# A change to a kernel

A Trainium2 kernel in raw Bass. Each change is traced through the code before it is run; then its result is given, and at the end why.

## The inputs

From the reference program:

~~~python
kernel_name = 'mk_xattn_ffn_d1_seqx_r4_7cec41'
~~~

The reference program's inputs, by name, type and shape:

~~~text
x: float32 [32, 256, 256]
ctx_1024: float32 [32, 77, 256]
mask_BxS2_bk0: bool [32, 77]
L0_xattn_ln_x_g: float32 [256]
L0_xattn_ln_x_b: float32 [256]
L0_xattn_ln_l_g: float32 [256]
L0_xattn_ln_l_b: float32 [256]
L0_xattn_q_gamma: float32 [64]
L0_xattn_k_gamma: float32 [64]
L0_xattn_W_q: float32 [256, 256]
L0_xattn_W_kv: float32 [256, 512]
L0_xattn_W_out: float32 [256, 256]
L0_xattn_b_out: float32 [256]
L0_ffn_gate_weight: float32 [8, 256]
L0_ffn_gate_bias: float32 [8]
L0_ffn_up_weights: float32 [8, 128, 256]
L0_ffn_down_weights: float32 [8, 256, 128]
L0_ffn_shared_up_weight: float32 [512, 256]
L0_ffn_shared_down_weight: float32 [256, 512]
~~~

## The kernel

This version passes the check below. Parts that the changes do not touch are left out, as marked.

~~~python
from contextlib import ExitStack
import concourse.bass as bass
from concourse import mybir
F32 = mybir.dt.float32
F32R = mybir.dt.float32r
U8 = mybir.dt.uint8
ALU = mybir.AluOpType
ACT = mybir.ActivationFunctionType
AX_X = mybir.AxisListType.X
LN_EPS = 1e-5
RMS_EPS = 1e-8
MASKED = 3.0e38
ROUTED_SCALE = 2.5
DMA = 16
def build(nc, x, ctx_in, mask, g_x, b_x, g_l, b_l, q_gamma, k_gamma, w_q, w_kv, w_out, b_out,
          gate_t, gate_bias, up_t, down_t, out):
    B, S, D = x.shape
    C = ctx_in.shape[1]
    P = 128
    DH = q_gamma.shape[0]
    H = D // DH
    T = S // P
    FT = D // P
    KEYS = S + C
    CH = 3
    KC = KEYS // CH
    KPAD = KEYS + KEYS % 2
    E = gate_t.shape[1]
    F = up_t.shape[1] // P
    FS = F - E
    PAIRS = F // 2
    SP_PAIRS = FS // 2
    U = T * H
    G = E // 4
    assert KC * CH == KEYS and KC <= P and D == 256 and S == 256 and 2 * DH == P and FS == 4
    ACC = 1 + 2 * E
    with ExitStack() as stack:
        def sb(name, shape, dt=F32):
            return stack.enter_context(nc.sbuf_tensor(name, shape, dt))
        def sem(name):
            return stack.enter_context(nc.semaphore(name))
        ident = sb("ident", [P, P])
# ... lines 43 to 56 left out
        w_hi, w_lo = sb("w_hi", [P, FT, 4 * D], F32R), sb("w_lo", [P, FT, 4 * D], F32R)
# ... lines 58 to 64 left out
        x_res = sb("x_res", [P, T, D])
# ... lines 66 to 82 left out
        v_sb = sb("v_sb", [KC, CH, D])
# ... lines 84 to 86 left out
        neg_max = sb("neg_max", [P, U])
        probs = sb("probs", [P, U, KEYS])
        row_sum = sb("row_sum", [P, U])
        row_inv = sb("row_inv", [P, U])
        PT_RING = 3
        SCORE_RING = 4
        probs_t = sb("probs_t", [KC, PT_RING, CH * P])
        attn = sb("attn", [P, U, DH])
        at_hi, at_lo = sb("at_hi", [P, FT, S], F32R), sb("at_lo", [P, FT, S], F32R)
        x1 = sb("x1", [P, T, D])
        stats2 = sb("stats2", [P, T, 6])
# ... lines 98 to 128 left out
        HID_RING = 3
# ... lines 130 to 133 left out
        attn_ps = stack.enter_context(nc.psum_tensor("attn_ps", [P, 4, 512], F32))
        up_ps = stack.enter_context(nc.psum_tensor("up_ps", [P, 2, 512], F32))
        down_ps = stack.enter_context(nc.psum_tensor("down_ps", [P, 2, 512], F32))
# ... lines 137 to 141 left out
        w_hi_done, w_lo_done = sem("w_hi_done"), sem("w_lo_done")
        gamma_done, head_sel_done = sem("gamma_done"), sem("head_sel_done")
        lnt_ps, q_ps, kv_ps, qn_ps, kt_ps = sem("lnt_ps"), sem("q_ps"), sem("kv_ps"), sem("qn_ps"), sem("kt_ps")
        score_ps, pt_ps, pv_ps = sem("score_ps"), sem("pt_ps"), sem("pv_ps")
        at_ps, out_ps, x2t_ps, logit_ps = sem("at_ps"), sem("out_ps"), sem("x2t_ps"), sem("logit_ps")
        up_done, down_done = sem("up_done"), sem("down_done")
        ln_full_done = sem("ln_full_done")
        q_hi_done, q_sq_done = sem("q_hi_done"), sem("q_sq_done")
        k_sq_done, v_done, k_hi_done = sem("k_sq_done"), sem("v_done"), sem("k_hi_done")
        prob_done, pt_done = sem("prob_done"), sem("pt_done")
        at_hi_done, x2_hi_done, exp_neg_done = sem("at_hi_done"), sem("x2_hi_done"), sem("exp_neg_done")
        relu_done, relu2_done = sem("relu_done"), sem("relu2_done")
        ln1_step, var1_done, x_hat_done, mask_done = sem("ln1_step"), sem("var1_done"), sem("x_hat_done"), sem("mask_done")
# ... lines 155 to 157 left out
        row_inv_done, attn_done, at_lo_done, x1_done = sem("row_inv_done"), sem("attn_done"), sem("at_lo_done"), sem("x1_done")
# ... lines 159 to 161 left out
        rstd1_done, ln_lo_done, x_res_done = sem("rstd1_done"), sem("ln_lo_done"), sem("x_res_done")
        q_scale_done, k_scale_done, rstd2_done, hid_lo_done = sem("q_scale_done"), sem("k_scale_done"), sem("rstd2_done"), sem("hid_lo_done")
        PARTS = (slice(1, 3), slice(0, 1))
        LN1_STEPS = 2 * (T + 1)
        LN2_STEPS = 2 * T
        ROUTER_STEPS = 23
        block = stack.enter_context(nc.Block())
        def steps(step):
            for b in range(B):
                step(b, b > 0, b < B - 1)
        @block.sync
        def _(sp):
            def load(b, first):
                if not first:
                    sp.wait_ge(x_hat_done, b)
                    sp.wait_ge(x_res_done, b)
                    sp.wait_ge(mask_done, b)
                sp.dma_start(x_in[:], x[b].rearrange("(t p) d -> p t d", p=P)).then_inc(x_loaded, DMA)
                sp.dma_start(c_in[:], ctx_in[b]).then_inc(c_loaded, DMA)
                sp.dma_start(mask_in[:], mask[b].partition_broadcast(P)).then_inc(mask_loaded, DMA)
            def store(b):
                sp.wait_ge(acc_done, b * ACC + ACC)
                sp.dma_start(out[b].rearrange("(t p) d -> p t d", p=P), acc[:]).then_inc(stored, DMA)
# ... lines 185 to 191 left out
            load(1, False)
            def step(b, experts, following):
                if following and not (isinstance(b, int) and b == 0):
                    load(b + 1, False)
                if experts:
                    store(b - 1)
# ... lines 198 to 201 left out
        def _(pe):
            def split_product(out_ap, stationary, moving, first, last):
                (s_hi, s_lo), (m_hi, m_lo) = stationary, moving
                nc.tensor.matmul(out_ap, s_hi, m_hi, start=first, stop=False)
                nc.tensor.matmul(out_ap, s_hi, m_lo, start=False, stop=False)
                return nc.tensor.matmul(out_ap, s_lo, m_hi, start=False, stop=last)
            def transpose_ln(b, experts):
                pe.wait_ge(x_hat_done, b + 1)
                if not (isinstance(b, int) and b == 0) and not experts:
                    pe.wait_ge(q_lo_done, b)
                for ft in range(FT):
                    if experts:
                        pe.wait_ge(relu_done, (b - 2) * PAIRS + PAIRS - 1 + ft)
                    for t in range(T):
                        nc.tensor.transpose(up_ps[:, ft, t * P:(t + 1) * P], x_hat[:, t, ft * P:(ft + 1) * P], ident[:])
                    nc.tensor.transpose(up_ps[:, ft, S:KEYS], c_hat[:, ft * P:(ft + 1) * P],
                                        ident[0:C, 0:C]).then_inc(lnt_ps, 1)
            def project_q(b):
                for ft in range(FT):
                    for k in range(FT):
                        cols = slice(ft * P, (ft + 1) * P)
                        last = split_product(up_ps[:, 0, ft * S:(ft + 1) * S],
                                             (w_hi[:, k, cols], w_lo[:, k, cols]),
                                             (ln_hi[:, k, 0:S], ln_lo[:, k, 0:S]), k == 0, k == FT - 1)
                last.then_inc(q_ps, 1)
            def project_kv(b, c):
                if c == 1:
                    pe.wait_ge(ln_hi_done, (b + 1) * FT)
                    pe.wait_ge(ln_lo_done, (b + 1) * FT)
                if not (isinstance(b, int) and b == 0):
                    pe.wait_ge(pt_done, b * U - {1: 2, 2: 1, 0: 0}[c])
                rows = slice(c * KC, (c + 1) * KC)
                for k in range(FT):
                    last = split_product(attn_ps[0:KC, c, :], (ln_hi[:, k, rows], ln_lo[:, k, rows]),
                                         (w_hi[:, k, D:3 * D], w_lo[:, k, D:3 * D]), k == 0, k == FT - 1)
                last.then_inc(kv_ps, 1)
            def sum_q_squares(b, first):
                pe.wait_ge(q_sq_done, b + 1)
                if first:
                    pe.wait_ge(head_sel_done, 1)
                for t in range(T):
                    for ft in range(FT):
                        last = nc.tensor.matmul(attn_ps[:, 0, t * H + 2 * ft:t * H + 2 * ft + 2],
                                                q_sq[:, ft, t * P:(t + 1) * P], head_sel[:], start=True, stop=True)
                last.then_inc(qn_ps, 1)
            def transpose_k(b):
                for part in range(2):
                    pe.wait_ge(k_rms_done, b * 2 + part + 1)
                    if part == 0:
                        pe.wait_ge(v_done, b * 2 + 1)
                    for ft in range(FT):
                        for c in range(PARTS[part].start, PARTS[part].stop):
                            last = nc.tensor.transpose(attn_ps[:, 1 + ft, c * KC:(c + 1) * KC],
                                                       k_rms[:, c, ft * P:(ft + 1) * P], ident[0:KC, 0:KC])
                        if part == 1:
                            last.then_inc(kt_ps, 1)
            def score_pair(b, pair, experts):
                t, ft = divmod(pair, FT)
                u = 2 * pair
# ... lines 261 to 276 left out
                for i, rows in enumerate((low, high)):
                    nc.tensor.matmul(banks[i], q_lo[rows, ft, cols], k_hi[rows, ft, :], start=False,
                                     stop=True).then_inc(score_ps, 1)
            def transpose_probs(b, u):
                pe.wait_ge(prob_done, b * U + u + 1)
                if u < PT_RING:
                    pe.wait_ge(masked_done, b * U + SCORE_RING + u + 1)
                else:
                    pe.wait_ge(pt_done, b * U + u + 1 - PT_RING)
                for c in range(CH):
                    last = nc.tensor.transpose(attn_ps[0:KC, u % PT_RING, c * P:(c + 1) * P],
                                               probs[:, u, c * KC:(c + 1) * KC], ident[:])
                last.then_inc(pt_ps, 1)
            def probs_times_v(b, u, first):
                if u == 0:
                    pe.wait_ge(masked_done, b * U + U)
                    pe.wait_ge(v_done, b * 2 + 2)
                pe.wait_ge(pt_done, b * U + u + 1)
                h = u % H
                for c in range(CH):
                    last = nc.tensor.matmul(attn_ps[:, 3, u * DH:(u + 1) * DH],
                                            probs_t[:, u % PT_RING, c * P:(c + 1) * P],
                                            v_sb[:, c, h * DH:(h + 1) * DH], start=(c == 0), stop=(c == CH - 1))
                last.then_inc(pv_ps, 1)
            def transpose_attn(b, following):
                pe.wait_ge(attn_done, b + 1)
                if following:
                    pe.wait_ge(ln_full_done, (b + 2) * FT)
                else:
                    pe.wait_ge(relu_done, b * PAIRS)
                for ft in range(FT):
                    for t in range(T):
                        last = nc.tensor.transpose(up_ps[:, ft, t * P:(t + 1) * P],
                                                   attn[:, t * H + 2 * ft:t * H + 2 * ft + 2, :], ident[:])
                    last.then_inc(at_ps, 1)
            def project_out(b):
                pe.wait_ge(at_hi_done, (b + 1) * FT)
                pe.wait_ge(at_lo_done, (b + 1) * FT)
                for t in range(T):
                    for k in range(FT):
                        cols = slice(t * P, (t + 1) * P)
                        last = split_product(attn_ps[:, 3, t * D:(t + 1) * D], (at_hi[:, k, cols], at_lo[:, k, cols]),
                                             (w_hi[:, k, 3 * D:4 * D], w_lo[:, k, 3 * D:4 * D]), k == 0, k == FT - 1)
                last.then_inc(out_ps, 1)
            def transpose_x2(b):
                pe.wait_ge(x2_hat_done, b + 1)
                for ft, bank in enumerate((attn_ps[:, 3, 0:S], up_ps[:, 1, 0:S])):
                    for t in range(T):
                        last = nc.tensor.transpose(bank[:, t * P:(t + 1) * P], x2_hat[:, t, ft * P:(ft + 1) * P],
                                                   ident[:])
                    last.then_inc(x2t_ps, 1)
            def router(b):
                pe.wait_ge(x2_hi_done, (b + 1) * FT)
                pe.wait_ge(x2_lo_done, (b + 1) * FT)
                for t in range(T):
                    for k in range(FT):
                        rows = slice(t * P, (t + 1) * P)
                        nc.tensor.matmul(attn_ps[:, 3, 2 * t * E:2 * (t + 1) * E], x2_hi[:, k, rows],
                                         gate_parts[:, k, :], start=k == 0, stop=False)
                        last = nc.tensor.matmul(attn_ps[:, 3, 2 * t * E:(2 * t + 1) * E], x2_lo[:, k, rows],
                                                gate_parts[:, k, 0:E], start=False, stop=k == FT - 1)
                last.then_inc(logit_ps, 1)
            def up(b, p, first, following=True):
                if first and p == 0:
                    pe.wait_ge(w_lo_done, 3)
# ... lines 342 to 346 left out
                if p >= 2 or not first:
                    pe.wait_ge(relu_done, b * PAIRS + p - 1)
                for j in range(2):
                    for k in range(FT):
# ... lines 351 to 354 left out
            def hidden(f, t):
                cols = slice((f % 2) * S + t * P, (f % 2) * S + (t + 1) * P)
                slot = (f // 2) % HID_RING
                return hid_hi[:, slot, cols], hid_lo[:, slot, cols]
            def down_shared(b, t, first):
                if t == 0:
                    pe.wait_ge(hid_hi_done, b * PAIRS + SP_PAIRS)
                    pe.wait_ge(hid_lo_done, b * PAIRS + SP_PAIRS)
                    if not first:
                        pe.wait_ge(acc_done, b * ACC)
                for f in range(FS):
                    last = split_product(down_ps[:, 0, t * D:(t + 1) * D], hidden(f, t),
                                         (down_hi[:, f, :], down_lo[:, f, :]), f == 0, f == FS - 1)
                if t == T - 1:
                    last.then_inc(down_done, 1)
            def down_expert(b, e, first):
                f = FS + e
                pe.wait_ge(hid_hi_done, b * PAIRS + f // 2 + 1)
                pe.wait_ge(hid_lo_done, b * PAIRS + f // 2 + 1)
                if e > 0:
                    pe.wait_ge(acc_done, b * ACC + 2 * e - 1)
                elif not first:
                    pe.wait_ge(acc_done, b * ACC - 2)
                for t in range(T):
                    last = split_product(down_ps[:, (e + 1) % 2, t * D:(t + 1) * D], hidden(f, t),
                                         (down_hi[:, f, :], down_lo[:, f, :]), True, True)
                last.then_inc(down_done, 1)
            def step(b, experts, following):
                first = isinstance(b, int) and b == 0
                f, f_first = (b - 1, isinstance(b, int) and b == 1)
                def ffn(what, n):
                    if experts:
                        if what == "up":
                            up(f, n, f_first)
                        elif what == "shared":
                            down_shared(f, n, f_first)
                        else:
                            down_expert(f, n, f_first)
# ... lines 393 to 405 left out
                transpose_probs(b, 0)
                ffn("up", 3)
                transpose_probs(b, 1)
                probs_times_v(b, 0, first)
                ffn("down", 0)
                transpose_probs(b, 2)
                probs_times_v(b, 1, first)
                ffn("up", 4)
                transpose_probs(b, 3)
                probs_times_v(b, 2, first)
                ffn("down", 1)
                transpose_probs(b, 4)
                probs_times_v(b, 3, first)
                ffn("down", 2)
                transpose_probs(b, 5)
                ffn("up", 5)
                probs_times_v(b, 4, first)
                ffn("down", 3)
                if following:
                    transpose_ln(b + 1, experts)
                probs_times_v(b, 5, first)
                transpose_probs(b, 6)
                ffn("down", 4)
                transpose_probs(b, 7)
                ffn("down", 5)
                probs_times_v(b, 6, first)
                probs_times_v(b, 7, first)
                if following:
                    project_kv(b + 1, 1)
                transpose_attn(b, following)
                if following:
                    project_kv(b + 1, 2)
                project_out(b)
                if following:
                    project_kv(b + 1, 0)
                    project_q(b + 1)
# ... lines 442 to 468 left out
        def _(act):
            def split_hi(n, dst, src):
                nc.scalar.activation(dst, src, ACT.Copy).then_inc(w_hi_done, 1)
            def ln_full(b, first):
                if not first:
                    act.wait_ge(ln_hi_done, b * FT)
                    act.wait_ge(ln_lo_done, b * FT)
                for ft in range(FT):
                    act.wait_ge(lnt_ps, b * FT + ft + 1)
                    for k, cols in enumerate((slice(0, S), slice(S, KEYS))):
                        last = nc.scalar.activation(ln_t[:, ft, cols], up_ps[:, ft, cols], ACT.Identity,
                                                    bias=ln_b[:, k, ft:ft + 1], scale=ln_g[:, k, ft:ft + 1])
                    last.then_inc(ln_full_done, 1)
            def q_out(b, first):
                act.wait_ge(q_ps, b + 1)
                if not first:
                    act.wait_ge(score_ps, b * U)
                    act.wait_ge(qn_ps, b)
                qv = up_ps[:, 0, :].rearrange("p (f s) -> p f s", f=FT)
                nc.scalar.activation(q_hi[:], qv, ACT.Copy).then_inc(q_hi_done, 1)
                nc.scalar.activation(q_sq[:], qv, ACT.Square).then_inc(q_sq_done, 1)
            def k_squares(b, part, first):
                act.wait_ge(kv_ps, b * CH + 2 + part)
                if not first:
                    act.wait_ge(k_sum_done, b * 2)
                nc.scalar.activation(k_sq[:, PARTS[part], :], attn_ps[0:KC, PARTS[part], 0:D],
                                     ACT.Square).then_inc(k_sq_done, 1)
            def v_out(b, part, first):
                if not first:
                    act.wait_ge(pv_ps, b * U)
                nc.scalar.activation(v_sb[:, PARTS[part], :], attn_ps[0:KC, PARTS[part], D:2 * D],
                                     ACT.Copy).then_inc(v_done, 1)
            def k_high(b, first):
                for ft in range(FT):
                    act.wait_ge(kt_ps, b * FT + ft + 1)
                    if not first:
                        act.wait_ge(score_ps, b * U)
                    nc.scalar.activation(k_hi[:, ft, 0:KEYS], attn_ps[:, 1 + ft, 0:KEYS], ACT.Copy,
                                         scale=gam_qk[:]).then_inc(k_hi_done, 1)
            def softmax(b, u, first):
                act.wait_ge(neg_max_done, b * T + u // H + 1)
                if not first:
                    act.wait_ge(pt_ps, b * U - U + u + 1)
                    act.wait_ge(row_inv_done, b)
                nc.scalar.activation(probs[:, u, :], masked[:, u, :], ACT.Exp, bias=neg_max[:, u:u + 1],
                                     scale=q_scale[:, u:u + 1], accum_out=row_sum[:, u:u + 1]).then_inc(prob_done, 1)
            def pt_out(b, u, first):
                act.wait_ge(pt_ps, b * U + u + 1)
                if not first or u >= PT_RING:
                    act.wait_ge(pv_ps, b * U + u + 1 - PT_RING)
                nc.scalar.activation(probs_t[:, u % PT_RING, :], attn_ps[0:KC, u % PT_RING, 0:CH * P],
                                     ACT.Copy).then_inc(pt_done, 1)
            def attn_high(b, first):
                if not first:
                    act.wait_ge(out_ps, b)
                for ft in range(FT):
                    act.wait_ge(at_ps, b * FT + ft + 1)
                    nc.scalar.activation(at_hi[:, ft, :], up_ps[:, ft, 0:S], ACT.Copy).then_inc(at_hi_done, 1)
            def x2_high(b, first):
                if not first:
                    act.wait_ge(up_done, b * PAIRS)
                for ft, bank in enumerate((attn_ps[:, 3, 0:S], up_ps[:, 1, 0:S])):
                    act.wait_ge(x2t_ps, b * FT + ft + 1)
                    nc.scalar.activation(x2_hi[:, ft, :], bank, ACT.Copy).then_inc(x2_hi_done, 1)
            def router_exp(b, first):
                act.wait_ge(logits_done, b + 1)
                if not first:
                    act.wait_ge(router_step, (b - 1) * ROUTER_STEPS + 1)
                nc.scalar.activation(exp_neg[:], logits[:], ACT.Exp, scale=-1.0).then_inc(exp_neg_done, 1)
            def hidden(b, p, first):
                act.wait_ge(up_done, b * PAIRS + p + 1)
                nc.scalar.activation(relu_sb[:, p % 2, :], up_ps[:, p % 2, :], ACT.Relu).then_inc(relu_done, 1)
                act.wait_ge(relu_done, b * PAIRS + p + 1)
                if not first or p >= 2:
                    act.wait_ge(hid_hi_done, b * PAIRS + p - 1)
                    act.wait_ge(hid_lo_done, b * PAIRS + p - 1)
                nc.scalar.activation(relu2[:, p % 2, :], relu_sb[:, p % 2, :], ACT.Square).then_inc(relu2_done, 1)
            def step(b, experts, following):
# ... lines 547 to 577 left out
                    ln_full(b + 1, False)
                pt_out(b, 6, first)
                pt_out(b, 7, first)
                attn_high(b, first)
                if following:
                    for part in range(2):
                        k_squares(b + 1, part, False)
# ... lines 585 to 602 left out
        def _(dve):
            def carry(slot):
                nc.vector.memset(carrier[:, slot:slot + 1], 0.0)
            def layer_norm1(b, first):
# ... lines 607 to 615 left out
                dve.wait_ge(ln1_step, k + T + 1)
                nc.vector.tensor_scalar(mask_row[:, S:KEYS], mask_in[:], -1.0, MASKED, ALU.add, ALU.mult).then_inc(mask_done, 1)
                if first:
                    dve.wait_ge(zeroed, 1)
# ... lines 620 to 627 left out
            def normalize1(b, first):
                dve.wait_ge(rstd1_done, b + 1)
                if not first:
                    dve.wait_ge(lnt_ps, b * FT)
                for t in range(T):
                    nc.vector.tensor_scalar(x_hat[:, t, :], x_in[:, t, :], mv1[:, t, 0:1], rstd1[:, t:t + 1],
                                            ALU.subtract, ALU.mult)
                nc.vector.tensor_scalar(c_hat[:], c_in[:], mv1[0:C, T, 0:1], rstd1[0:C, T:T + 1],
                                        ALU.subtract, ALU.mult).then_inc(x_hat_done, 1)
            def ln_high(b, first):
                if not first:
                    dve.wait_ge(q_ps, b)
                for ft in range(FT):
                    dve.wait_ge(ln_full_done, b * FT + ft + 1)
                    nc.vector.tensor_copy(ln_hi[:, ft, :], ln_t[:, ft, :]).then_inc(ln_hi_done, 1)
            def q_low(b):
                dve.wait_ge(q_hi_done, b + 1)
                dve.wait_ge(q_sq_done, b + 1)
                nc.vector.tensor_tensor(q_lo[:], up_ps[:, 0, :].rearrange("p (f s) -> p f s", f=FT), q_hi[:],
                                        ALU.subtract).then_inc(q_lo_done, 1)
            def q_norms(b, first):
                dve.wait_ge(qn_ps, b + 1)
                if not first:
                    dve.wait_ge(q_scale_done, b)
                nc.vector.tensor_scalar(q_norm[:], attn_ps[:, 0, 0:U], DH * RMS_EPS * RMS_EPS, None,
                                        ALU.max).then_inc(q_norm_done, 1)
            def k_norms(b, part, first):
                cs = PARTS[part]
                cols = slice(cs.start * H, cs.stop * H)
                dve.wait_ge(k_sq_done, b * 2 + part + 1)
                nc.vector.tensor_reduce(k_sum[:, cols], k_sq[:, cs, :].rearrange("p c (h d) -> p (c h) d", d=DH), AX_X,
                                        ALU.add).then_inc(k_sum_done, 1)
                dve.wait_ge(k_sum_done, b * 2 + part + 1)
                if not first:
                    dve.wait_ge(k_scale_done, b * 2)
                nc.vector.tensor_scalar(k_norm[:, cols], k_sum[:, cols], 1.0 / DH, RMS_EPS * RMS_EPS, ALU.mult,
                                        ALU.max).then_inc(k_norm_done, 1)
            def k_normalize(b, part, first):
                cs = PARTS[part]
                n = cs.stop - cs.start
                dve.wait_ge(k_scale_done, b * 2 + part + 1)
                dve.wait_ge(v_done, b * 2 + part + 1)
                if not first:
                    dve.wait_ge(kt_ps, b * FT)
                nc.vector.tensor_tensor(
                    k_rms[:, cs, :].rearrange("p c (h d) -> p c h d", d=DH),
                    attn_ps[0:KC, cs, 0:D].rearrange("p c (h d) -> p c h d", d=DH),
                    k_scale[:, cs.start * H:cs.stop * H].rearrange("p (c h) -> p c h", c=n).unsqueeze(3)
                    .to_broadcast([KC, n, H, DH]), ALU.mult).then_inc(k_rms_done, 1)
            def k_low(b, ft):
                dve.wait_ge(k_hi_done, b * FT + ft + 1)
                nc.vector.scalar_tensor_tensor(k_lo[:, ft, 0:KEYS], attn_ps[:, 1 + ft, 0:KEYS], gam_qk[:],
                                               k_hi[:, ft, 0:KEYS], ALU.mult, ALU.subtract).then_inc(k_lo_done, 1)
            def mask_scores(b, u, first):
                if u % 2 == 0:
                    dve.wait_ge(score_ps, b * U + u + 2)
                    if not first:
                        dve.wait_ge(prob_done, b * U - U + u + 2)
                    if u == 0:
                        dve.wait_ge(mask_done, b + 1)
                    carry(1 + u // 2)
                nc.vector.tensor_tensor_reduce(masked[:, u, :], attn_ps[:, u % SCORE_RING, 0:KEYS], mask_row[:], 1.0, -MASKED,
                                               ALU.add, ALU.max, row_max[:, u:u + 1]).then_inc(masked_done, 1)
            def negate_max(b, t):
                cols = slice(t * H, (t + 1) * H)
                dve.wait_ge(masked_done, b * U + (t + 1) * H)
                dve.wait_ge(q_scale_done, b + 1)
                nc.vector.scalar_tensor_tensor(neg_max[:, cols], row_max[:, cols], -1.0, q_scale[:, cols],
                                               ALU.mult, ALU.mult).then_inc(neg_max_done, 1)
            def invert_sums(b):
                dve.wait_ge(prob_done, b * U + U)
                nc.vector.reciprocal(row_inv[:], row_sum[:]).then_inc(row_inv_done, 1)
            def attn_out(b, first):
                dve.wait_ge(row_inv_done, b + 1)
                dve.wait_ge(pv_ps, b * U + U)
                if not first:
                    dve.wait_ge(at_ps, b * FT)
                nc.vector.tensor_tensor(attn[:], attn_ps[:, 3, :].rearrange("p (u d) -> p u d", d=DH),
                                        row_inv[:].unsqueeze(2).to_broadcast([P, U, DH]), ALU.mult).then_inc(attn_done, 1)
            def attn_low(b):
                for ft in range(FT):
                    dve.wait_ge(at_hi_done, b * FT + ft + 1)
                    nc.vector.tensor_tensor(at_lo[:, ft, :], up_ps[:, ft, 0:S], at_hi[:, ft, :],
                                            ALU.subtract).then_inc(at_lo_done, 1)
            def layer_norm2(b, first):
                k = b * LN2_STEPS
                dve.wait_ge(out_ps, b + 1)
                dve.wait_ge(x_res_done, b + 1)
                nc.vector.tensor_tensor(x1[:], attn_ps[:, 3, :].rearrange("p (t d) -> p t d", d=D), x_res[:],
                                        ALU.add).then_inc(x1_done, 1)
                dve.wait_ge(x1_done, b + 1)
                for t in range(T):
                    nc.vector.bn_stats(stats2[:, t, :], x1[:, t, :]).then_inc(ln2_step, 1)
                dve.wait_ge(ln2_step, k + T)
                carry(0)
                for t in range(T):
                    nc.vector.bn_aggr(mv2[:, t, :], stats2[:, t, :]).then_inc(ln2_step, 1)
                dve.wait_ge(ln2_step, k + LN2_STEPS)
                if not first:
                    dve.wait_ge(rstd2_done, b)
                nc.vector.tensor_scalar(var2[:], mv2[:, :, 1], LN_EPS, None, ALU.add).then_inc(var2_done, 1)
            def normalize2(b, first):
                dve.wait_ge(rstd2_done, b + 1)
                if not first:
                    dve.wait_ge(x2t_ps, b * FT)
                for t in range(T):
                    last = nc.vector.tensor_scalar(x2_hat[:, t, :], x1[:, t, :], mv2[:, t, 0:1], rstd2[:, t:t + 1],
                                                   ALU.subtract, ALU.mult)
                last.then_inc(x2_hat_done, 1)
            def x2_low(b):
                for ft, bank in enumerate((attn_ps[:, 3, 0:S], up_ps[:, 1, 0:S])):
                    dve.wait_ge(x2_hi_done, b * FT + ft + 1)
                    nc.vector.tensor_tensor(x2_lo[:, ft, :], bank, x2_hi[:, ft, :],
                                            ALU.subtract).then_inc(x2_lo_done, 1)
            def route(b, *levels):
                for level in levels:
                    route_level(b, level)
            def route_level(b, level):
# ... lines 746 to 749 left out
                if level == 0:
                    dve.wait_ge(logit_ps, b + 1)
                elif level == 1:
                    dve.wait_ge(exp_neg_done, b + 1)
# ... lines 754 to 760 left out
                elif level == 2:
                    nc.vector.reciprocal(score[:], sig_den[:]).then_inc(router_step, 1)
                elif level == 3:
                    nc.vector.tensor_tensor(biased[:], score[:], gbias[:].unsqueeze(1).to_broadcast([P, T, E]),
# ... lines 765 to 810 left out
            def hidden_high(b, p, first):
                dve.wait_ge(relu2_done, b * PAIRS + p + 1)
                used = {0: -4, 1: -2, 2: 0, 3: 1, 4: 1, 5: 3}[p]
                if p >= HID_RING or not first:
                    dve.wait_ge(down_done, b * (E + 1) + used)
                nc.vector.tensor_copy(hid_hi[:, p % HID_RING, :], relu2[:, p % 2, :]).then_inc(hid_hi_done, 1)
            def add_shared(b, first):
                dve.wait_ge(down_done, b * (E + 1) + 1)
                if not first:
                    dve.wait_ge(stored, b * DMA)
                nc.vector.tensor_tensor(acc[:], down_ps[:, 0, :].rearrange("p (t d) -> p t d", d=D), x1[:],
                                        ALU.add).then_inc(acc_done, 1)
            def add_expert(b, e):
                dve.wait_ge(down_done, b * (E + 1) + e + 2)
                if e == 0:
                    dve.wait_ge(router_step, b * ROUTER_STEPS + ROUTER_STEPS)
                for t in range(T):
                    dve.wait_ge(acc_done, b * ACC + (2 * e + t if e else 1))
                    nc.vector.scalar_tensor_tensor(acc[:, t, :], down_ps[:, (e + 1) % 2, t * D:(t + 1) * D],
                                                   route_w[:, t, e:e + 1], acc[:, t, :], ALU.mult,
                                                   ALU.add).then_inc(acc_done, 1)
            def split_lo(dst, src, hi):
                nc.vector.tensor_tensor(dst, src, hi, ALU.subtract).then_inc(w_lo_done, 1)
            def step(b, experts, following):
                first = isinstance(b, int) and b == 0
                f, f_first = b - 1, isinstance(b, int) and b == 1
                def high(p):
                    if experts:
                        hidden_high(f, p, f_first)
                def add(e):
                    if experts:
                        add_expert(f, e)
                def routing(*levels):
                    if experts:
                        route(f, *levels)
# ... lines 846 to 878 left out
                routing(17)
                high(3)
                routing(18)
                add(0)
                if following:
                    normalize1(b + 1, False)
                add(1)
# ... lines 886 to 888 left out
                add(3)
                if following:
                    ln_high(b + 1, False)
                invert_sums(b)
                add(4)
                attn_out(b, first)
                add(5)
                attn_low(b)
                if following:
                    k_norms(b + 1, 0, False)
                layer_norm2(b, first)
# ... lines 900 to 916 left out
            dve.wait_ge(vectors_in, 10 * DMA)
            nc.vector.tensor_tensor(gam_qk[:], gam_q[:], gam_k[:], ALU.mult).then_inc(gamma_done, 1)
            normalize1(0, True)
            dve.wait_ge(w_hi_done, 1)
# ... lines 921 to 949 left out
            def inverse_root(dst, src, done):
                nc.gpsimd.tensor_tensor(dst, src, minus_half[0:src.shape[0], 0:src.shape[1]], ALU.pow).then_inc(done, 1)
            def rstd_first(b, first):
                pool.wait_ge(var1_done, b + 1)
                if not first:
                    pool.wait_ge(x_hat_done, b)
                inverse_root(rstd1[:], var1[:], rstd1_done)
            def ln_low(b):
                for ft in range(FT):
                    pool.wait_ge(ln_hi_done, b * FT + ft + 1)
                    nc.gpsimd.tensor_tensor(ln_lo[:, ft, :], ln_t[:, ft, :], ln_hi[:, ft, :],
                                            ALU.subtract).then_inc(ln_lo_done, 1)
            def residual(b, first):
                pool.wait_ge(x_loaded, b * DMA + DMA)
                if not first:
                    pool.wait_ge(x1_done, b)
                nc.gpsimd.tensor_tensor(x_res[:], x_in[:], bout_row[:].unsqueeze(1).to_broadcast([P, T, D]),
                                        ALU.add).then_inc(x_res_done, 1)
            def q_scales(b, first):
                pool.wait_ge(q_norm_done, b + 1)
                if not first:
                    pool.wait_ge(prob_done, b * U)
                inverse_root(q_scale[:], q_norm[:], q_scale_done)
            def k_scales(b, part, first):
                cols = slice(PARTS[part].start * H, PARTS[part].stop * H)
                pool.wait_ge(k_norm_done, b * 2 + part + 1)
                if not first:
                    pool.wait_ge(k_rms_done, b * 2)
                inverse_root(k_scale[:, cols], k_norm[:, cols], k_scale_done)
            def rstd_second(b, first):
                pool.wait_ge(var2_done, b + 1)
                if not first:
                    pool.wait_ge(x2_hat_done, b)
                inverse_root(rstd2[:], var2[:], rstd2_done)
            def hidden_low(b, p):
                pool.wait_ge(hid_hi_done, b * PAIRS + p + 1)
                nc.gpsimd.tensor_tensor(hid_lo[:, p % HID_RING, :], relu2[:, p % 2, :], hid_hi[:, p % HID_RING, :],
                                        ALU.subtract).then_inc(hid_lo_done, 1)
            def step(b, experts, following):
                first = isinstance(b, int) and b == 0
                def low(p):
                    if experts:
                        hidden_low(b - 1, p)
# ... lines 993 to 1034 left out
_INS = ["x", "ctx", "mask", "g_x", "b_x", "g_l", "b_l", "q_gamma", "k_gamma", "w_q", "w_kv", "w_out", "b_out",
        "gate_t", "gate_bias", "up_t", "down_t"]
def kernel(x, ctx_1024, mask_BxS2_bk0, L0_xattn_ln_x_g, L0_xattn_ln_x_b, L0_xattn_ln_l_g, L0_xattn_ln_l_b,
# ... lines 1038 to 1055 left out
    for name, a in zip(_INS, given):
        a = np.ascontiguousarray(a)
        arrays[f"in_{name}"] = a
        args.append(nc.dram_tensor(f"in_{name}", a.shape, mybir.dt.from_np(a.dtype), kind="ExternalInput").ap())
    out = nc.dram_tensor("out", x.shape, mybir.dt.float32, kind="ExternalOutput").ap()
# ... lines 1061 to 1064 left out
~~~

## The check

Each version is built for the chip and then run in the instruction-level simulator with its race detector on. The run must end, and the outputs must be finite and agree with the reference within bounds. A version can fail by a data race, a semaphore race, a deadlock, NaN or inf, wrong values, a read of memory that it has not written, or a refusal by the build. The simulator fills memory that was never written with NaN and refuses most reads of bytes that still belong to an earlier tile.

## Change 1, to the kernel above

~~~diff
--- before.py
+++ after.py
@@ -87,11 +87,13 @@
         neg_max = sb("neg_max", [P, U])
         probs = sb("probs", [P, U, KEYS])
         row_sum = sb("row_sum", [P, U])
-        row_inv = sb("row_inv", [P, U])
+        row_inv = sb("row_inv", [P, U, DH])
         PT_RING = 3
         SCORE_RING = 4
-        probs_t = sb("probs_t", [KC, PT_RING, CH * P])
-        attn = sb("attn", [P, U, DH])
+        PT_SB = 4
+        probs_t = sb("probs_t", [KC, PT_SB, CH * P])
+        inv_t = sb("inv_t", [P, FT, S])
+        attn = sb("attn", [P, FT, S])
         at_hi, at_lo = sb("at_hi", [P, FT, S], F32R), sb("at_lo", [P, FT, S], F32R)
         x1 = sb("x1", [P, T, D])
         stats2 = sb("stats2", [P, T, 6])
@@ -142,13 +144,13 @@
         w_hi_done, w_lo_done = sem("w_hi_done"), sem("w_lo_done")
         gamma_done, head_sel_done = sem("gamma_done"), sem("head_sel_done")
         lnt_ps, q_ps, kv_ps, qn_ps, kt_ps = sem("lnt_ps"), sem("q_ps"), sem("kv_ps"), sem("qn_ps"), sem("kt_ps")
-        score_ps, pt_ps, pv_ps = sem("score_ps"), sem("pt_ps"), sem("pv_ps")
-        at_ps, out_ps, x2t_ps, logit_ps = sem("at_ps"), sem("out_ps"), sem("x2t_ps"), sem("logit_ps")
+        score_ps, pt_ps, pv_ps, inv_ps = sem("score_ps"), sem("pt_ps"), sem("pv_ps"), sem("inv_ps")
+        out_ps, x2t_ps, logit_ps = sem("out_ps"), sem("x2t_ps"), sem("logit_ps")
         up_done, down_done = sem("up_done"), sem("down_done")
         ln_full_done = sem("ln_full_done")
         q_hi_done, q_sq_done = sem("q_hi_done"), sem("q_sq_done")
         k_sq_done, v_done, k_hi_done = sem("k_sq_done"), sem("v_done"), sem("k_hi_done")
-        prob_done, pt_done = sem("prob_done"), sem("pt_done")
+        prob_done, pt_done, inv_done = sem("prob_done"), sem("pt_done"), sem("inv_done")
         at_hi_done, x2_hi_done, exp_neg_done = sem("at_hi_done"), sem("x2_hi_done"), sem("exp_neg_done")
         relu_done, relu2_done = sem("relu_done"), sem("relu2_done")
         ln1_step, var1_done, x_hat_done, mask_done = sem("ln1_step"), sem("var1_done"), sem("x_hat_done"), sem("mask_done")
@@ -162,6 +164,7 @@
         rstd1_done, ln_lo_done, x_res_done = sem("rstd1_done"), sem("ln_lo_done"), sem("x_res_done")
         q_scale_done, k_scale_done, rstd2_done, hid_lo_done = sem("q_scale_done"), sem("k_scale_done"), sem("rstd2_done"), sem("hid_lo_done")
         PARTS = (slice(1, 3), slice(0, 1))
+        PV = U // 2
         LN1_STEPS = 2 * (T + 1)
         LN2_STEPS = 2 * T
         ROUTER_STEPS = 23
@@ -287,37 +290,45 @@
                     last = nc.tensor.transpose(attn_ps[0:KC, u % PT_RING, c * P:(c + 1) * P],
                                                probs[:, u, c * KC:(c + 1) * KC], ident[:])
                 last.then_inc(pt_ps, 1)
-            def probs_times_v(b, u, first):
-                if u == 0:
+            def probs_times_v(b, pair):
+                t, ft = divmod(pair, FT)
+                if pair == 0:
                     pe.wait_ge(masked_done, b * U + U)
                     pe.wait_ge(v_done, b * 2 + 2)
-                pe.wait_ge(pt_done, b * U + u + 1)
-                h = u % H
+                pe.wait_ge(pt_done, b * U + 2 * pair + 2)
+                cols = slice(ft * S + t * P, ft * S + (t + 1) * P)
                 for c in range(CH):
-                    last = nc.tensor.matmul(attn_ps[:, 3, u * DH:(u + 1) * DH],
-                                            probs_t[:, u % PT_RING, c * P:(c + 1) * P],
-                                            v_sb[:, c, h * DH:(h + 1) * DH], start=(c == 0), stop=(c == CH - 1))
+                    for i in range(2):
+                        h = 2 * ft + i
+                        last = nc.tensor.matmul(attn_ps[i * DH:(i + 1) * DH, 3, cols],
+                                                v_sb[:, c, h * DH:(h + 1) * DH],
+                                                probs_t[:, (2 * pair + i) % PT_SB, c * P:(c + 1) * P],
+                                                start=(c == 0), stop=(c == CH - 1))
                 last.then_inc(pv_ps, 1)
-            def transpose_attn(b, following):
-                pe.wait_ge(attn_done, b + 1)
+            def spread_inverse(b, t, following):
+                pe.wait_ge(row_inv_done, b * T + t + 1)
+                if following:
+                    pe.wait_ge(ln_full_done, (b + 1) * FT + 1)
+                else:
+                    pe.wait_ge(relu_done, b * PAIRS)
+                for ft in range(FT):
+                    u = t * H + 2 * ft
+                    last = nc.tensor.transpose(up_ps[:, 0, ft * S + t * P:ft * S + (t + 1) * P],
+                                               row_inv[:, u:u + 2, :], ident[:])
+                last.then_inc(inv_ps, 1)
+            def project_out(b, t, following):
                 if following:
                     pe.wait_ge(ln_full_done, (b + 2) * FT)
                 else:
                     pe.wait_ge(relu_done, b * PAIRS)
-                for ft in range(FT):
-                    for t in range(T):
-                        last = nc.tensor.transpose(up_ps[:, ft, t * P:(t + 1) * P],
-                                                   attn[:, t * H + 2 * ft:t * H + 2 * ft + 2, :], ident[:])
-                    last.then_inc(at_ps, 1)
-            def project_out(b):
-                pe.wait_ge(at_hi_done, (b + 1) * FT)
-                pe.wait_ge(at_lo_done, (b + 1) * FT)
-                for t in range(T):
-                    for k in range(FT):
-                        cols = slice(t * P, (t + 1) * P)
-                        last = split_product(attn_ps[:, 3, t * D:(t + 1) * D], (at_hi[:, k, cols], at_lo[:, k, cols]),
-                                             (w_hi[:, k, 3 * D:4 * D], w_lo[:, k, 3 * D:4 * D]), k == 0, k == FT - 1)
-                last.then_inc(out_ps, 1)
+                pe.wait_ge(at_hi_done, b * T + t + 1)
+                pe.wait_ge(at_lo_done, b * T + t + 1)
+                for k in range(FT):
+                    cols = slice(t * P, (t + 1) * P)
+                    last = split_product(up_ps[:, 1, t * D:(t + 1) * D], (at_hi[:, k, cols], at_lo[:, k, cols]),
+                                         (w_hi[:, k, 3 * D:4 * D], w_lo[:, k, 3 * D:4 * D]), k == 0, k == FT - 1)
+                if t == T - 1:
+                    last.then_inc(out_ps, 1)
             def transpose_x2(b):
                 pe.wait_ge(x2_hat_done, b + 1)
                 for ft, bank in enumerate((attn_ps[:, 3, 0:S], up_ps[:, 1, 0:S])):
@@ -406,36 +417,34 @@
                 transpose_probs(b, 0)
                 ffn("up", 3)
                 transpose_probs(b, 1)
-                probs_times_v(b, 0, first)
                 ffn("down", 0)
                 transpose_probs(b, 2)
-                probs_times_v(b, 1, first)
+                probs_times_v(b, 0)
                 ffn("up", 4)
                 transpose_probs(b, 3)
-                probs_times_v(b, 2, first)
                 ffn("down", 1)
                 transpose_probs(b, 4)
-                probs_times_v(b, 3, first)
+                probs_times_v(b, 1)
                 ffn("down", 2)
                 transpose_probs(b, 5)
                 ffn("up", 5)
-                probs_times_v(b, 4, first)
                 ffn("down", 3)
+                probs_times_v(b, 2)
                 if following:
                     transpose_ln(b + 1, experts)
-                probs_times_v(b, 5, first)
                 transpose_probs(b, 6)
                 ffn("down", 4)
                 transpose_probs(b, 7)
                 ffn("down", 5)
-                probs_times_v(b, 6, first)
-                probs_times_v(b, 7, first)
+                spread_inverse(b, 0, following)
+                spread_inverse(b, 1, following)
+                probs_times_v(b, 3)
                 if following:
                     project_kv(b + 1, 1)
-                transpose_attn(b, following)
+                project_out(b, 0, following)
                 if following:
                     project_kv(b + 1, 2)
-                project_out(b)
+                project_out(b, 1, following)
                 if following:
                     project_kv(b + 1, 0)
                     project_q(b + 1)
@@ -495,7 +504,7 @@
                                      ACT.Square).then_inc(k_sq_done, 1)
             def v_out(b, part, first):
                 if not first:
-                    act.wait_ge(pv_ps, b * U)
+                    act.wait_ge(pv_ps, b * PV)
                 nc.scalar.activation(v_sb[:, PARTS[part], :], attn_ps[0:KC, PARTS[part], D:2 * D],
                                      ACT.Copy).then_inc(v_done, 1)
             def k_high(b, first):
@@ -509,21 +518,28 @@
                 act.wait_ge(neg_max_done, b * T + u // H + 1)
                 if not first:
                     act.wait_ge(pt_ps, b * U - U + u + 1)
-                    act.wait_ge(row_inv_done, b)
+                    act.wait_ge(row_inv_done, b * T)
                 nc.scalar.activation(probs[:, u, :], masked[:, u, :], ACT.Exp, bias=neg_max[:, u:u + 1],
                                      scale=q_scale[:, u:u + 1], accum_out=row_sum[:, u:u + 1]).then_inc(prob_done, 1)
             def pt_out(b, u, first):
                 act.wait_ge(pt_ps, b * U + u + 1)
-                if not first or u >= PT_RING:
-                    act.wait_ge(pv_ps, b * U + u + 1 - PT_RING)
-                nc.scalar.activation(probs_t[:, u % PT_RING, :], attn_ps[0:KC, u % PT_RING, 0:CH * P],
+                if not first or u >= PT_SB:
+                    act.wait_ge(pv_ps, b * PV + (u - PT_SB) // 2 + 1)
+                nc.scalar.activation(probs_t[:, u % PT_SB, :], attn_ps[0:KC, u % PT_RING, 0:CH * P],
                                      ACT.Copy).then_inc(pt_done, 1)
-            def attn_high(b, first):
+            def inverse_out(b, t, first):
+                act.wait_ge(inv_ps, b * T + t + 1)
+                if not first:
+                    act.wait_ge(attn_done, b * T)
+                cols = slice(t * P, (t + 1) * P)
+                nc.scalar.activation(inv_t[:, :, cols], up_ps[:, 0, :].rearrange("p (f s) -> p f s", f=FT)[:, :, cols],
+                                     ACT.Copy).then_inc(inv_done, 1)
+            def attn_high(b, t, first):
+                act.wait_ge(attn_done, b * T + t + 1)
                 if not first:
                     act.wait_ge(out_ps, b)
-                for ft in range(FT):
-                    act.wait_ge(at_ps, b * FT + ft + 1)
-                    nc.scalar.activation(at_hi[:, ft, :], up_ps[:, ft, 0:S], ACT.Copy).then_inc(at_hi_done, 1)
+                cols = slice(t * P, (t + 1) * P)
+                nc.scalar.activation(at_hi[:, :, cols], attn[:, :, cols], ACT.Copy).then_inc(at_hi_done, 1)
             def x2_high(b, first):
                 if not first:
                     act.wait_ge(up_done, b * PAIRS)
@@ -578,7 +594,10 @@
                     ln_full(b + 1, False)
                 pt_out(b, 6, first)
                 pt_out(b, 7, first)
-                attn_high(b, first)
+                inverse_out(b, 0, first)
+                inverse_out(b, 1, first)
+                attn_high(b, 0, first)
+                attn_high(b, 1, first)
                 if following:
                     for part in range(2):
                         k_squares(b + 1, part, False)
@@ -694,26 +713,32 @@
                 dve.wait_ge(q_scale_done, b + 1)
                 nc.vector.scalar_tensor_tensor(neg_max[:, cols], row_max[:, cols], -1.0, q_scale[:, cols],
                                                ALU.mult, ALU.mult).then_inc(neg_max_done, 1)
-            def invert_sums(b):
-                dve.wait_ge(prob_done, b * U + U)
-                nc.vector.reciprocal(row_inv[:], row_sum[:]).then_inc(row_inv_done, 1)
-            def attn_out(b, first):
-                dve.wait_ge(row_inv_done, b + 1)
-                dve.wait_ge(pv_ps, b * U + U)
-                if not first:
-                    dve.wait_ge(at_ps, b * FT)
-                nc.vector.tensor_tensor(attn[:], attn_ps[:, 3, :].rearrange("p (u d) -> p u d", d=DH),
-                                        row_inv[:].unsqueeze(2).to_broadcast([P, U, DH]), ALU.mult).then_inc(attn_done, 1)
-            def attn_low(b):
-                for ft in range(FT):
-                    dve.wait_ge(at_hi_done, b * FT + ft + 1)
-                    nc.vector.tensor_tensor(at_lo[:, ft, :], up_ps[:, ft, 0:S], at_hi[:, ft, :],
-                                            ALU.subtract).then_inc(at_lo_done, 1)
+            def invert_sums(b, t, first):
+                cols = slice(t * H, (t + 1) * H)
+                dve.wait_ge(prob_done, b * U + (t + 1) * H)
+                if not first:
+                    dve.wait_ge(inv_ps, b * T)
+                nc.vector.reciprocal(row_inv[:, cols, :], row_sum[:, cols].unsqueeze(2)
+                                     .to_broadcast([P, H, DH])).then_inc(row_inv_done, 1)
+            def attn_out(b, t, first):
+                dve.wait_ge(inv_done, b * T + t + 1)
+                dve.wait_ge(pv_ps, b * PV + (t + 1) * FT)
+                if not first:
+                    dve.wait_ge(at_hi_done, b * T)
+                cols = slice(t * P, (t + 1) * P)
+                nc.vector.tensor_tensor(attn[:, :, cols],
+                                        attn_ps[:, 3, :].rearrange("p (f s) -> p f s", f=FT)[:, :, cols],
+                                        inv_t[:, :, cols], ALU.mult).then_inc(attn_done, 1)
+            def attn_low(b, t):
+                dve.wait_ge(at_hi_done, b * T + t + 1)
+                cols = slice(t * P, (t + 1) * P)
+                nc.vector.tensor_tensor(at_lo[:, :, cols], attn[:, :, cols], at_hi[:, :, cols],
+                                        ALU.subtract).then_inc(at_lo_done, 1)
             def layer_norm2(b, first):
                 k = b * LN2_STEPS
                 dve.wait_ge(out_ps, b + 1)
                 dve.wait_ge(x_res_done, b + 1)
-                nc.vector.tensor_tensor(x1[:], attn_ps[:, 3, :].rearrange("p (t d) -> p t d", d=D), x_res[:],
+                nc.vector.tensor_tensor(x1[:], up_ps[:, 1, :].rearrange("p (t d) -> p t d", d=D), x_res[:],
                                         ALU.add).then_inc(x1_done, 1)
                 dve.wait_ge(x1_done, b + 1)
                 for t in range(T):
@@ -879,6 +904,7 @@
                 routing(17)
                 high(3)
                 routing(18)
+                invert_sums(b, 0, first)
                 add(0)
                 if following:
                     normalize1(b + 1, False)
@@ -889,11 +915,13 @@
                 add(3)
                 if following:
                     ln_high(b + 1, False)
-                invert_sums(b)
+                invert_sums(b, 1, first)
                 add(4)
-                attn_out(b, first)
+                attn_out(b, 0, first)
                 add(5)
-                attn_low(b)
+                attn_out(b, 1, first)
+                attn_low(b, 0)
+                attn_low(b, 1)
                 if following:
                     k_norms(b + 1, 0, False)
                 layer_norm2(b, first)
~~~

### Trace

1. Hunks in order.
- Buffers: `row_inv` becomes [P, U, DH]; `probs_t` gets `PT_SB = 4` slots; new `inv_t` [P, FT, S]; `attn` becomes [P, FT, S].
- Semaphores: `at_ps` goes; `inv_ps` and `inv_done` come; `PV = U // 2`.
- PE `probs_times_v` works per pair, operands swapped, output in `attn_ps[i*DH:(i+1)*DH, 3, cols]`.
- PE `transpose_attn` is replaced by `spread_inverse`, which writes `up_ps[:, 0, ...]`; `project_out` runs per t and writes `up_ps[:, 1, ...]`.
- PE step is reordered.
- ACT: new thresholds in `v_out`, `softmax`, `pt_out`; new `inverse_out` reads `up_ps[:, 0]`; `attn_high` reads `attn` in SBUF.
- DVE: `invert_sums`, `attn_out`, `attn_low` run per t; `layer_norm2` reads `up_ps[:, 1]`; the step is reordered.

2. Constants. D = S = 256, P = 128, DH = 64, so H = 4, T = 2, FT = 2, U = 8, PV = 4. Parts of each `step` are left out, and nothing below rests on them.

3. Ring of `probs_t`. Pair p reads slots (2p) % 4 and (2p+1) % 4 after `pt_done >= 8b + 2p + 2`. `pt_out(u)` waits `pv_ps >= 4b + (u-4)//2 + 1`. For b = 1: u = 0, 1 give 3, which is pair 2 of batch 0, the last reader of slots 0 and 1; u = 2, 3 give 4; u = 4, 5 give 5, pair 0; u = 6, 7 give 6, pair 1. Each threshold names the last reader of the slot. `v_out` waits `pv_ps >= 4b`, the last `v_sb` read.

4. PV matmuls. lhsT `v_sb` is [KC, 64], rhs is [KC, 128], output is 64 partitions by 128 columns, starting at partition 0 or 64. Two groups are open in bank 3, both with `start=True`. The Trainium skill, PSUM — Partial Sum Buffer, states that the first matmul clears bits only in the quadrants it writes, so partitions 0-63 and 64-127 do not disturb each other. Columns are ft·256 + t·128: 0, 256, 128, 384 for pairs 0 to 3, matching the `(f s)` view in `attn_out`.

5. `spread_inverse` shape and values. `row_inv[:, u:u+2, :]` is [128, 2, 64], transposed to [128, 128], partition i·64+d holding the inverse sum of head 2ft+i, which matches the PV layout. `row_inv` is written by `invert_sums(b, t)` after `prob_done >= 8b + 4(t+1)`, and PE waits `row_inv_done >= 2b + t + 1`. The rewrite in the next batch waits `inv_ps >= 2b`. `softmax` waits `row_inv_done >= 2b` before rewriting `row_sum`. These counts agree.

6. Earlier readers of `up_ps[:, 0]`. With `following`, the wait is `ln_full_done >= 2(b+1) + 1`, the ft = 0 read of `ln_full(b+1)`. Otherwise `relu_done >= b * PAIRS` covers the last Relu read. That side closes.

7. Can ACT read bank 0 of `up_ps` while PE still writes it? `up_ps[:, 0, :]` is 512 fp32, one bank, on all 128 partitions. For b = 0, PE issues `spread_inverse(b, 0, following)`, writing columns 0:128 and 256:384 and raising `inv_ps` to 1. It then issues `spread_inverse(b, 1, following)`, writing columns 128:256 and 384:512. The second call waits on `row_inv_done >= 2` and `ln_full_done >= 3`. It has no wait on `inv_done`. ACT `inverse_out(b, 0, first)` waits only `inv_ps >= 1`, and its read of columns 0:128 and 256:384 is thereby released before the t = 1 transposes.

8. Does an indirect chain order them? ACT runs `pt_out(b, 7)` before `inverse_out(b, 0)`; that needs `pt_ps >= 8`, raised by `transpose_probs(b, 7)`, which precedes both spreads on PE. So ACT learns nothing of the second spread. In the other direction, `row_inv_done >= 2` comes from `invert_sums(b, 1)`, which precedes `attn_out(b, 0)` on DVE, the first waiter on `inv_done`; `ln_full(b+1)` precedes `inverse_out` on ACT. So PE learns nothing of the read. The TensorE write and the ScalarE read of one bank on the same quadrants are unordered in every batch. The columns are disjoint, but the same PSUM page of the Trainium skill states that two engines on one bank and quadrant collide whether or not they touch the same bytes. This is a bank conflict.

9. Bank 3 of `attn_ps`. `attn_out(b, 0)` waits `inv_done >= 1` and `pv_ps >= 0·4 + 1·2 = 2` for b = 0, then reads columns 0:128 and 256:384. PE `probs_times_v(b, 3)` writes columns 384:512 of bank 3, after both spreads, waiting only `pt_done >= 8`. Pair 2 is complete by then, since `inv_ps >= 1` follows it on PE. Pair 3 is issued after the instruction that raises `inv_ps` to 1, and carries no wait on `attn_done`. The DVE read and the pair 3 write of bank 3 are unordered: a second bank conflict. The old `attn_out` waited `pv_ps >= b*U + U`, the whole bank, and that wait was narrowed.

10. `up_ps[:, 1]` in `project_out`. It waits `ln_full_done >= 2(b+2)`, the ft = 1 read, and `at_hi_done`, `at_lo_done >= 2b + t + 1`. The t = 0 group stops before t = 1 starts, so the second `start` clears bits only. `layer_norm2` reads after `out_ps >= b + 1`, raised at t = 1. `transpose_x2` overwrites it after `x2_hat_done`, which follows `x1_done` on DVE. Its bank 3 write follows `attn_out` through the same chain.

11. `project_q(b+1)` overwrites `up_ps[:, 0]`. PE has waited `at_hi_done >= 2b + 2`, raised by `attn_high(b, 1)`, which waited `attn_done >= 2b + 2`, whose `attn_out` waited `inv_done >= 2b + 2`. Both `inverse_out` reads are thus complete. The removed `at_ps` wait in `attn_out` is replaced by `at_hi_done >= 2b`; `at_lo` reads of `attn` are covered through `layer_norm2`'s wait on `out_ps`.

12. Cycles. `pt_out(b, 6)` needs `pv_ps >= 4b + 2`, pair 1, issued early. `transpose_probs(b, 5)` needs `pt_done >= 8b + 3`, and pair 2 needs `8b + 6`, whose `pt_out(5)` needs pair 0 only. `invert_sums(b, 0)` needs four softmaxes; where they sit on ACT is left out. In the tail, spread, `inverse_out`, `attn_out`, `attn_high`, `attn_low`, `project_out` form a forward chain. No cycle appears in the printed lines.

13. Weighing. Shapes, values and ring counts hold. Two unordered same-bank pairs remain, both present from batch 0. The first met is `inverse_out(0, 0)` reading `up_ps` bank 0 against the transposes of `spread_inverse(0, 1)`; the second is `attn_out(0, 0)` against pair 3 in bank 3. The missing order holds on every schedule. The forecast is a data race, reported as a PSUM bank conflict.

Verdict before the run: it fails with a data race (chance of passing: 15 in 100).

### Result

The version failed with a data race.

~~~text
PsumBankConflict: PSUM bank conflict (core 0): PE WRITE(up_ps) and the earlier Activation READ(up_ps) both use PSUM bank 4, partitions 0-31, and nothing orders them: the earlier instruction is Activation instruction #37 and engine PE is only synchronized with Activation instructions through #34.
Prior Instruction I-12508 : ACT Activation wait:S[inv_ps]>=1 out=[dt.float32@inv_t_set:[[512, 128], [256, 2], [1, 128]]] in=[dt.float32@up_ps_set:[[1024, 128], [256, 2], [1, 128]], 0, 1, 0] func=ActivationFunctionType.Copy  update:S[inv_done]++1
Current Instruction I-476 :  PE Matmult wait:S[ln_full_done]>=3 out=[dt.float32@up_ps_set+128:[[1024, 128], [1, 128]]] in=[dt.float32@ident_set:[[128, 128], [1, 128]], dt.float32@row_inv_set+256:[[512, 128], [1, 128]]] start_tensor_calc=True stop_tensor_calc=True is_transpose=True tile_size=(128, 128) tile_position=(0, 0) 
~~~

## Trying a fix

Steps 7 and 8 found it: I-12508, released by `inv_ps` >= 1, is `inverse_out(0, 0)`; I-476, waiting `ln_full_done` >= 3, belongs to `spread_inverse(0, 1)`. Readers must await every write of their bank. Step 9's narrowed `pv_ps` wait is the same slip, mended alike.

~~~diff
--- before.py
+++ after.py
@@ -529,5 +529,5 @@
                                      ACT.Copy).then_inc(pt_done, 1)
             def inverse_out(b, t, first):
-                act.wait_ge(inv_ps, b * T + t + 1)
+                act.wait_ge(inv_ps, (b + 1) * T)
                 if not first:
                     act.wait_ge(attn_done, b * T)
@@ -723,5 +723,5 @@
             def attn_out(b, t, first):
                 dve.wait_ge(inv_done, b * T + t + 1)
-                dve.wait_ge(pv_ps, b * PV + (t + 1) * FT)
+                dve.wait_ge(pv_ps, (b + 1) * PV)
                 if not first:
                     dve.wait_ge(at_hi_done, b * T)
~~~

Both spreads now precede any `inverse_out` read, and all four pairs precede any `attn_out` read. No cycle is added: `spread_inverse(b, 1)` needs `row_inv_done` from before `attn_out`, and pair 3 needs `pt_done` from before `inverse_out`. The later writes of both banks already follow the reads by steps 10 and 11. A left-out wait that still counts a renumbered semaphore the old way, or a fault that shows only in later batches, is the remaining risk. Chance of passing: 83 in 100.

The patched version passed the check.

The run confirms that the two hunks together clear the reported conflict; the second was not tested alone, and the patched version was not run on a chip. The patch cures the fault but gives up reading one half before the other is written. "Readers must await every write of their bank" is too strong: `spread_inverse(b, 1)` could wait on `inv_done` instead, and pair 3 on `attn_done`.

## Why change 1 failed

The rule comes from the Trainium skill, PSUM — Partial Sum Buffer: two engines on one bank and quadrant collide even at disjoint columns. Before the change, `transpose_attn` gave each ft a bank of its own and counted `at_ps` per ft, and `attn_out` waited `b * U + U`, the whole of bank 3. A chip would be harmed whenever the two overlap: status 1004 and likely wrong reads (not run).

The trace in hindsight. The forecast was right; steps 7 and 8 decided it. The second conflict of step 9 was not reported, because the run stopped at the first. It follows from the code, and the patched version widens that wait as well, so no run shows it alone. Step 12 left the position of the softmaxes on ACT open; the patched version passed with `invert_sums` where the change put it, so no deadlock came of it in this run.

To carry over. When a PSUM producer and its evacuation are split into column halves with a semaphore count per half, check whether the halves share a bank and quadrant. If they do, the read of the first half needs an order against the matmul or transpose that writes the second.
